# A change to a kernel

A Trainium2 kernel in raw Bass. Each change is traced through the code before it is run; then its result is given, and at the end why.

## The inputs

The reference program's inputs, by name, type and shape:

~~~text
x: float32 [8, 112, 256]
ctx_1024: float32 [8, 375, 256]
mask_Bx1xSxS2_bk1: bool [8, 1, 112, 375]
g_xattn: float32 [1]
g_ffn: float32 [1]
L0_xattn_Wq: float32 [256, 256]
L0_xattn_bq: float32 [256]
L0_xattn_Wk: float32 [256, 256]
L0_xattn_bk: float32 [256]
L0_xattn_Wv: float32 [256, 256]
L0_xattn_bv: float32 [256]
L0_xattn_Wo: float32 [256, 256]
L0_xattn_bo: float32 [256]
L0_ffn_W1: float32 [256, 64]
L0_ffn_b1: float32 [64]
L0_ffn_W2: float32 [64, 8]
L0_ffn_b2: float32 [8]
L0_ffn_Wa: float32 [8, 256, 1024]
L0_ffn_Wb: float32 [8, 1024, 256]
~~~

## The kernel

This version passes the check below. Parts that the changes do not touch are left out, as marked.

~~~python
from contextlib import ExitStack
import concourse.bass as bass
from concourse import mybir
F32 = mybir.dt.float32
F16 = mybir.dt.float16
BF16 = mybir.dt.bfloat16
U8 = mybir.dt.uint8
U32 = mybir.dt.uint32
ALU = mybir.AluOpType
ACT = mybir.ActivationFunctionType
AX = mybir.AxisListType
B, SQ, D, SK = 8, 112, 256, 375
NH, HD = 16, 16
DT = D // 128
KC = 3
CK = SK // KC
PAIRS = NH // 2
COUPLES = PAIRS // 2
HP = PAIRS // 2
QUAD = 4 * SQ
KROW = PAIRS * SK + 8
FF, NZ, RH, TOPK = 1024, 8, 64, 3
# ... lines 23 to 29 left out
CHUNK = 1024
PART = 512
PARTS = 8
NPART = NZ * PARTS
RING = 6
PRING = 5
ROUTES = ((0, B - 3), (B - 3, 3))
VC = HD + 1
ST_BANKS = (2, 3)
O_BANK = 5
MISC_BANKS, TAIL_BANKS = (4, 6, 7), (6, 7)
def parts_at(b, slot):
# ... lines 42 to 48 stand in the diff
    return range(0)
def there(b):
    return 0 <= b < B
def made(b):
    return b + 2 if b >= 0 else B
def slot_uses(b, slot):
    n, m, o = b + 1, made(b), b - 1
    every = (
        (("MX1", b), ("CX0", m), ("CX1", m), ("XT", m), ("OT", o), ("K0", m)),
        (("K1", m), ("Q", m), ("X2T", b - 2)),
        (("MX0", n), ("V0", n), ("ON", o)),
        (("V1", n), ("OP", o)),
# ... lines 61 to 67 stand in the diff
    "V0": lambda i: ("v_done", 2 * i + 1), "V1": lambda i: ("v_done", 2 * i + 2), "XT": lambda i: ("xt_done", i + 1),
    "X2T": lambda i: ("pooled_done", i + 1), "BO": lambda i: ("bo_ready", 1), "MX0": lambda i: ("ms_done", 2 * i + 1),
    "MX1": lambda i: ("ms_done", 2 * i + 2), "CX0": lambda i: ("cx0_done", i + 1),
    "CX1": lambda i: ("cx1_done", i + 1), "Q": lambda i: ("qlo_done", i + 1), "OT": lambda i: ("on_done", i + 1),
    "K0": lambda i: ("klo_done", 2 * i + 1), "K1": lambda i: ("klo_done", 2 * i + 2), "ON": lambda i: ("ot_done", i + 1),
# ... lines 73 to 75 left out
class Spare:
    def __init__(self):
        names = list(AHEAD)
        banks = [MISC_BANKS[i % len(MISC_BANKS)] for i in range(len(AHEAD))]
        for b in range(-1, B):
            for slot in range(4):
                for name in slot_uses(b, slot):
# ... lines 83 to 87 left out
        self.at = {name: i for i, name in enumerate(names)}
        self.names, self.banks = names, banks
    def bank(self, name):
        return self.banks[self.at[name]]
    def full(self, name):
        return self.at[name] + 1
# ... lines 94 to 99 left out
    def before(self, name):
        return self.freed(self.at[name], self.bank(name))
    def last(self, bank):
        return self.freed(len(self.names), bank)
class Steps:
    def __init__(self, eng, sem):
        self.eng, self.sem, self.n = eng, sem, 0
    def link(self, ins):
        ins.then_inc(self.sem, 1)
        self.n += 1
        self.eng.wait_ge(self.sem, self.n)
def need(eng, sem, n):
    if n > 0:
        eng.wait_ge(sem, n)
def flamingo_layer(nc, x, ctx, mask, g_xattn, g_ffn, Wq, bq, Wk, bk, Wv, bv, Wo, bo,
                   W1, b1, W2, b2, Wa, Wb, out):
    with ExitStack() as stack:
# ... lines 117 to 120 left out
        k_scr = nc.dram_tensor("k_scr", [B, DT, HD, 2, PAIRS, SK], F16).ap()
        q_scr = nc.dram_tensor("q_scr", [B, DT, 2, HD, PAIRS, SQ], F16).ap()
        r_scr = nc.dram_tensor("r_scr", [B, SQ, D], F32).ap()
        x2_scr = nc.dram_tensor("x2_scr", [B, 128, 2 * DT * SQ], F16).ap()
        wa = sb("wa", [128, NZ * 2 * DT * FF], F16)
        wb = sb("wb", [128, NZ * 2 * FT * D], F16)
        stage = sb("stage", [128, RING, PART])
        wqkvo = sb("wqkvo", [128, 4, DT, D])
        bq_c = sb("bq_c", [128, DT])
        bk_c = sb("bk_c", [128, DT])
        bv_c = sb("bv_c", [128, DT])
        bo_r = sb("bo_r", [128, D])
        w1_s = sb("w1_s", [128, DT, RH])
        w2_s = sb("w2_s", [RH, NZ])
        b1_c = sb("b1_c", [RH, 1])
        b2_r = sb("b2_r", [B, NZ])
        gates = sb("gates", [128, 2])
# ... lines 138 to 143 left out
        one = sb("one", [B, 1])
        ctx_s = sb("ctx_s", [CK, KC, D])
        ctxT = sb("ctxT", [128, DT, SK + 1])
        kst = sb("kst", [128, 2, PAIRS * SK], F16)
        qbd = sb("qbd", [128, 2, 2, PAIRS, SQ], F16)
        vp = sb("vp", [CK + 1, 2, KC, NH, VC])
        pT = sb("pT", [CK + 1, PRING, QUAD])
        mask_s = sb("mask_s", [SQ, SK], U8)
        maskb = sb("maskb", [KQ, 2, SK], BF16)
# ... lines 153 to 155 left out
        xa = sb("xa", [SQ, D])
        tT = sb("tT", [128, DT * SQ])
        xr = sb("xr", [SQ, 2, D])
        x2 = sb("x2", [SQ, D])
        rows = sb("rows", [SQ, D])
# ... lines 161 to 175 left out
        lg = sb("lg", [B, NZ])
        top = sb("top", [B, NZ])
        few = sb("few", [B, 5])
        nmx, zs, zr, ts, tr = (few[:, i:i + 1] for i in range(5))
        ez = sb("ez", [B, NZ])
        pz = sb("pz", [B, NZ])
        ptop = sb("ptop", [B, NZ])
        pidx = [sb("pidx0", [B, NZ], U32), sb("pidx1", [B, NZ], U32)]
# ... lines 184 to 189 left out
        guest = wb[:, (NZ - 1) * 4 * CHUNK:NZ * 4 * CHUNK]
        n_ctx, n_k = 2 * DT * (SK + 1), DT * 2 * SK
# ... lines 192 to 194 left out
        wq_in = wa[:, NZ * 4 * CHUNK - 2 * DT * D:NZ * 4 * CHUNK].bitcast(F32).rearrange("p (t n) -> p t n", t=DT)
        wq_p = wqkvo[:, 0, :, :].rearrange("p k (t i j) -> p (k t) i j", t=DT, i=HD)
        x2b = ctxT[:].rearrange("p a f -> p (a f)")[:, 0:2 * DT * SQ].bitcast(F16).rearrange("p (a f) -> p a f", a=2)
        kst_flat = kst[:].rearrange("p a f -> p (a f)")
        h_w = kst_flat[:, 0:2 * FT * SQ].bitcast(F32)
        wst3 = wqkvo[:, 0:3, :, :].rearrange("p n t d -> p (n t d)").bitcast(F16)
        wst1 = qbd[:, 0, :, :, :].rearrange("p e j f -> p (e j f)")[:, 0:CHUNK]
        ob = [kst_flat[0:SQ, 2 * FF + 2 * D * i:2 * FF + 2 * D * (i + 1)].bitcast(F32) for i in range(2)]
        rb = [xa[:], kst_flat[0:SQ, 2 * FF + 4 * D:2 * FF + 6 * D].bitcast(F32)]
        hT = stage[:].rearrange("p a f -> p (a f)")[:, 0:2 * FT * SQ].bitcast(F16).rearrange("p (a f) -> p a f", a=2)
        bank = stack.enter_context(nc.psum_tensor("bank", [128, 8, 512], F32))
# ... lines 206 to 212 stand in the diff
                 "mask_ready ln1_var ln1_rstd xn_done ln2_var ln2_rstd x2_done x2hi_done x2lo_done res_done pool_chain dve_step "
                 "h_act lg_done nmx_done e_done idx_done wdiag_done wbc_done idx_loaded "
                 "wst_done g1_done gelu_done hthi_done htlo_done g2_done y_done r_loaded0 r_loaded1 x2b_loaded0 x2b_loaded1 out_written0 out_written1").split()
        s = {n: sem(n) for n in names}
        k_written = [s["k_written0"], s["k_written1"]]
        kq_in = [[s["kq_in00"], s["kq_in01"]], [s["kq_in10"], s["kq_in11"]]]
        rq_in = [s["rq_in0"], s["rq_in1"]]
        xr_loaded = [s["xr_loaded0"], s["xr_loaded1"]]
        r_loaded = [s["r_loaded0"], s["r_loaded1"]]
# ... lines 222 to 227 stand in the diff
            return b * NH + 2 * p + e
        def view_w(ap):
            return ap.rearrange("(t p) n -> p t n", p=128)
        def spare_bank(name):
            return bank[:, spare.bank(name), :]
        def part_dst(k, hl):
            z, q = k // PARTS, k % PARTS
            t = wa if q < 4 else wb
            at = z * (4 * CHUNK) + hl * (2 * CHUNK) + (q % 4) * PART
# ... lines 237 to 242 stand in the diff
            def load_x(b):
                if there(b):
                    need(sp, s["xt_done"], b)
                    sp.dma_start(xa[:, :], x[b, :, :]).then_inc(s["x_loaded"], 16)
            def load_ctx(b):
                if there(b):
                    need(sp, s["cx1_done"], b)
                    need(sp, s["cx0_done"], b)
                    for lo, hi in ((0, SQ), (SQ, CK)):
                        sp.dma_start(ctx_s[lo:hi, :, :], ctx[b, :, :].rearrange("(c r) d -> r c d", r=CK)[lo:hi, :, :]).then_inc(s["ctx_loaded"], 16)
            def load_mask(b):
                if there(b):
                    need(sp, s["mask_ready"], b)
                    sp.dma_start(mask_s[:, :], mask[b, :, :]).then_inc(s["mask_loaded"], 16)
            def write_q(b):
                if there(b):
                    for a in range(2):
                        sp.wait_ge(s["qlo_done" if a else "qhi_done"], b + 1 if a else 2 * b + 2)
                        sp.dma_start(q_scr[b, :, a, :, :, :].rearrange("t i j f -> (i j) t f"),
                                     q_hl[:, :, a, :]).then_inc(s["q_written"], 16)
            def write_k(b, t):
                if there(b):
# ... lines 265 to 290 stand in the diff
                    need(sp, s["pe_st"], tile(b - 1, 2 * h + 2, 0))
                    sp.dma_start(rq[SQ:KQ, h, :, :, :].rearrange("c j g q -> c (j g q)"),
                                 ms[:, h, :, :].rearrange("r g q -> r (g q)")).then_inc(rq_in[h], 16)
            def load_parts(b, slot):
                for k in parts_at(b + (slot + 2) // 4, (slot + 2) % 4)[::2]:
                    z, q = k // PARTS, k % PARTS
                    i = k % RING
                    need(sp, s["lo_done"], k - RING + 2)
# ... lines 299 to 302 left out
                    else:
                        sp.dma_start(dst.rearrange("p a (f n) -> p (a f) n", n=D),
                                     Wb[z, (q - 4) * 256:(q - 2) * 256, :].rearrange("(f p) n -> p f n", p=128)).then_inc(part_loaded[i // 2], 16)
            def load_xr(b):
                if there(b):
                    need(sp, s["r_written"], b * 16 - 16)
                    sp.dma_start(xr[:, b % 2, :], x[b, :, :]).then_inc(xr_loaded[b % 2], 16)
            def store_r(b):
                if there(b):
                    sp.wait_ge(s["res_done"], b + 1)
                    sp.dma_start(r_scr[b, :, :], xr[:, b % 2, :]).then_inc(s["r_written"], 16)
            def store_x2(b):
                if there(b):
                    sp.wait_ge(s["x2lo_done"], b + 1)
                    sp.dma_start(x2_scr[b, :, :], x2T[:].rearrange("p a f -> p (a f)")).then_inc(s["x2_written"], 16)
            def load_r(b):
                sp.wait_ge(s["r_written"], b * 16 + 16)
                sp.dma_start(rb[b % 2], r_scr[b, :, :]).then_inc(r_loaded[b % 2], 16)
            def load_x2(b):
                sp.wait_ge(s["x2_written"], b * 16 + 16)
# ... lines 323 to 330 left out
            load_x(0)
            load_ctx(0)
            sp.dma_start(bk_c[:, :], bk.rearrange("(t p) -> p t", p=128), allow_slow_non_contiguous=True).then_inc(s["bk_loaded"], 16)
            for t in range(DT):
                sp.dma_start(bq_c[:, t:t + 1], bass.AP(bq.tensor, t * 128, [[1, HD], [HD, PAIRS], [1, 1]]), allow_slow_non_contiguous=True).then_inc(s["bq_loaded"], 16)
            load_mask(0)
# ... lines 337 to 371 stand in the diff
                write_q(m)
                move_max(n, 0)
                load_parts(b, 2)
                if b == B - 1:
                    store_index(0)
                    sp.wait_ge(s["xt_done"], B)
                    load_r(0)
# ... lines 379 to 386 stand in the diff
            load_xr(B - 1)
            store_r(B - 2)
            sp.wait_ge(s["pe_st"], tile(B, 0, 0))
# ... lines 390 to 406 left out
        def _(pool):
            g = nc.gpsimd
            chain = Steps(pool, s["pool_chain"])
# ... lines 410 to 416 left out
            def norm(ve_, nm_, rstd_, nmr_, ready, n, signal):
                pool.wait_ge(ready, n)
                chain.link(g.tensor_tensor(rstd_[:, :], ve_[:, :], half[0:SQ, :], ALU.pow))
                g.tensor_tensor(nmr_[:, :], nm_[:, :], rstd_[:, :], ALU.mult).then_inc(signal, 1)
            def norm1(b):
                if there(b):
                    norm(ve, nm, rstd, nmr, s["ln1_var"], b + 1, s["ln1_rstd"])
# ... lines 424 to 426 left out
            def add_bo(b):
                if there(b):
                    pool.wait_ge(s["bo_ready"], 1)
                    pool.wait_ge(xr_loaded[b % 2], 16 * (b // 2) + 16)
                    g.tensor_tensor(xr[:, b % 2, :], xr[:, b % 2, :], bo_r[0:SQ, :], ALU.add).then_inc(s["xr_ready"], 1)
            chain.link(g.memset(half[:, :], -0.5))
            chain.link(g.memset(ident[:, :], 0.0))
            g.affine_select(out=ident[:, :], in_=ident[:, :], compare_op=ALU.not_equal, fill=1.0,
                            base=0, pattern=[[-1, 128]], channel_multiplier=1).then_inc(s["ident_ready"], 1)
            norm1(0)
            pool.wait_ge(s["ident_ready"], 1)
            g.tensor_copy(rq[0:SQ, :, :, :, :].rearrange("p h j g f -> p (h j g) f"),
                          bass.AP(ident, 0, [[128, SQ], [0, 16], [1, SQ]])).then_inc(s["rq_ready"], 1)
            chain.link(g.memset(one[:, :], 1.0))
# ... lines 441 to 451 stand in the diff
                    for k in parts_at(b + (slot + 1) // 4, (slot + 1) % 4):
                        scale_part(k)
                    if slot == 0:
                        norm2(b - 2)
                    if slot == 2:
                        add_bo(b - 1)
                    if slot == 3:
# ... lines 459 to 470 stand in the diff
        @block.scalar
        def _(act):
            a = nc.scalar
            a.dma_start(wqkvo[:, 1, :, :], view_w(Wk)).then_inc(s["wk_loaded"], 16)
            a.dma_start(wq_in, view_w(Wq)).then_inc(s["wq_loaded"], 16)
            def exp_tile(b, g, c):
                if there(b):
                    t = tile(b, g, c)
# ... lines 479 to 485 stand in the diff
                    act.wait_ge(s["pe_pv"], b * COUPLES + COUPLES)
                    if b > 0:
                        full(act, ("OT", b - 1))
                    a.activation(o_sb[:, :], bank[:, O_BANK, 0:QUAD], ACT.Copy).then_inc(s["act_o"], 1)
            def xt_copy(b):
                if there(b):
                    name = ("XT", b)
# ... lines 493 to 499 left out
            def x2_hi(b):
                if there(b):
                    name = ("X2T", b)
                    full(act, name)
                    need(act, s["x2_written"], b * 16)
                    a.activation(x2T[:, 0, :], spare_bank(name)[:, 0:DT * SQ], ACT.Copy).then_inc(s["x2hi_done"], 1)
            def mask_bias(b):
                if there(b):
                    act.wait_ge(s["mask_loaded"], b * 16 + 16)
                    need(act, s["dve_max"], s1_no(b - 1, 0, 0))
                    need(act, s["pe_st"], tile(b - 1, 0, 0))
                    if b == 0:
                        act.wait_ge(s["zeroed"], 3)
                    a.activation(maskb[0:SQ, b % 2, 0:SK], mask_s[:, :], ACT.Copy, scale=MASKED).then_inc(s["mask_ready"], 1)
# ... lines 514 to 517 left out
            def normed2(b):
                if there(b):
                    act.wait_ge(s["ln2_rstd"], b + 1)
                    need(act, s["res_done"], b)
# ... lines 522 to 524 left out
            def v_copy(b, half_):
                if there(b):
                    name = ("V%d" % half_, b)
                    full(act, name)
                    c, n, rows_ = ((0, 2, CK), (2, 1, CK + 1))[half_]
                    at = (b % 2) * (KC * NH * VC) + c * (NH * VC)
                    if b == 0:
                        act.wait_ge(s["ones_ready"], 2)
                    a.activation(bass.AP(vp, at, [[2 * KC * NH * VC, rows_], [VC, n * NH], [1, HD]]),
                                 spare_bank(name)[0:rows_, 0:n * D].rearrange("p (h i) -> p h i", i=HD), ACT.Copy,
                                 scale=vsc[0:rows_, :]).then_inc(s["v_done"], 1)
            def tanh_gates():
                act.wait_ge(s["g_loaded"], 32)
                a.activation(tgate[:, :], gates[:, :], ACT.Tanh).then_inc(s["gates_ready"], 1)
                act.wait_ge(s["gates_ready"], 1)
                act.wait_ge(s["wo_loaded"], 16)
                wo = wqkvo[:, 3, :, :].rearrange("p t n -> p (t n)")
                a.activation(wo, wo, ACT.Copy, scale=tgate[:, 0:1]).then_inc(s["wo_scaled"], 1)
            def max_copy(b, h):
                if there(b):
                    name = ("MX%d" % h, b)
                    full(act, name)
                    need(act, rq_in[h], 16 * b)
                    a.activation(ms[:, h, :, :].rearrange("r g q -> r (g q)"),
                                 spare_bank(name).bitcast(BF16)[0:12, 0:2 * SQ], ACT.Copy).then_inc(s["ms_done"], 1)
            def cx_copy(b):
                if there(b):
                    name = ("CX0", b)
                    full(act, name)
                    a.activation(ctxTs[b % 2][:, 0, 0:SK], spare_bank(name)[:, 0:SK], ACT.Copy, accum_out=ctxTs[b % 2][:, 0, SK:SK + 1]).then_inc(s["cx0_done"], 1)
            def q_hi(b):
                if there(b):
                    name = ("Q", b)
                    full(act, name)
                    need(act, s["q_written"], b * 32)
                    for t in range(DT):
                        a.activation(q_hl[:, t, 0, :], spare_bank(name)[:, t * SQ:(t + 1) * SQ], ACT.Identity,
                                     bias=bq_c[:, t:t + 1]).then_inc(s["qhi_done"], 1)
            def k_hi(b, t):
                if there(b):
                    name = ("K%d" % t, b)
                    full(act, name)
                    need(act, k_written[t], b * 16)
                    a.activation(k_hl[:, t, 0, :], spare_bank(name)[:, 0:SK], ACT.Identity, bias=bk_c[:, t:t + 1]).then_inc(s["khi_done"], 1)
            def w_hi(k):
                if 0 <= k < NPART:
                    if k == NPART - PARTS // 2:
                        full(act, ("V1", B - 1))
                        act.wait_ge(k_written[0], 16 * B)
                        act.wait_ge(k_written[1], 16 * B)
                        act.wait_ge(s["q_written"], 32 * B)
                    act.wait_ge(s["scaled"], k + 1)
                    a.activation(part_dst(k, 0), stage[:, k % RING, :], ACT.Copy).then_inc(s["hi_done"], 1)
            def route_hidden(g):
                n = ROUTES[g][1]
                act.wait_ge(s["const_loaded"], 80)
                full(act, ("H", g))
                a.activation(h_s[:, 0:n], spare_bank(("H", g))[0:RH, 0:n], ACT.Tanh, bias=b1_c[:, :], scale=1.0 / SQ).then_inc(s["h_act"], 1)
# ... lines 583 to 587 left out
            cx_copy(0)
            xt_copy(0)
            act.wait_ge(s["wq_loaded"], 16)
            a.activation(wq_p[:, :, :, :], wq_in.rearrange("p k (t j i) -> p (k t) i j", t=DT, i=HD), ACT.Copy, scale=HD ** -0.5).then_inc(s["wq_scaled"], 1)
            act.wait_ge(s["bq_loaded"], 32)
            a.activation(bq_c[:, :], bq_c[:, :], ACT.Copy, scale=HD ** -0.5).then_inc(s["wq_scaled"], 1)
# ... lines 594 to 601 stand in the diff
            k_hi(1, 0)
            k_hi(1, 1)
            xt_copy(1)
            q_hi(1)
            mask_bias(1)
            for b in range(-1, B):
# ... lines 608 to 611 left out
                cx_copy(m)
# ... lines 613 to 615 left out
                for k in parts_at(b, 0):
                    w_hi(k)
# ... lines 618 to 623 left out
                q_hi(m)
                for k in parts_at(b, 1):
                    w_hi(k)
# ... lines 627 to 635 left out
                for k in parts_at(b, 2):
                    w_hi(k)
                exp_tile(b, 3, 0)
                exp_tile(b, 3, 1)
# ... lines 640 to 650 stand in the diff
                act.wait_ge(s["wbc_done"], 1 if u // TOPK < ROUTES[1][0] else 2)
                need(act, s["g2_done"], u - 1)
                for hf in range(2):
                    act.wait_ge(s["g1_done"], 2 * u + hf + 1)
                    need(act, s["htlo_done"], 2 * u - 1 + hf)
# ... lines 656 to 660 left out
            act.wait_ge(s["lo_done"], NPART)
# ... lines 662 to 679 left out
        def _(dve):
            v = nc.vector
            st = Steps(dve, s["dve_step"])
            def row_max(b, p):
                if there(b):
                    if p == 0:
                        dve.wait_ge(s["mask_ready"], b + 1)
                    if p % HP == 0 and b > 0:
                        full(dve, ("MX%d" % (p // HP), b - 1))
                    for e in range(2):
                        dve.wait_ge(s["pe_s1"], s1_no(b, p, e) + 1)
                        v.tensor_tensor_reduce(out=bank[0:SQ, e, 0:SK], in0=bank[0:SQ, e, 0:SK], in1=maskb[0:SQ, b % 2, 0:SK],
                                               scale=-1.0, scalar=FLOOR, op0=ALU.add, op1=ALU.min,
                                               accum_out=peaks[:, p // 2, TOP, p % 2 * 2 + e:p % 2 * 2 + e + 1]).then_inc(s["dve_max"], 1)
            def less_upper(to, of, g):
                st.link(v.tensor_reduce(peaks[:, g:g + 2, NEG, :], uppers[:, g:g + 2, of, :, 1:2], AX.X, ALU.add, negate=True))
                return v.tensor_reduce(peaks[:, g:g + 2, to, :], bass.AP(peaks, (g * 4 + of) * 4, [[COUPLES * 16, SQ], [16, 2], [1, 4], [(NEG - of) * 4, 2]]),
                                       AX.X, ALU.add)
            def split_max(b, h):
                if there(b):
                    dve.wait_ge(s["dve_max"], s1_no(b, 4 * h + 4, 0))
                    need(dve, s["on_done"], b - 1)
                    st.link(less_upper(MID, TOP, 2 * h))
                    less_upper(LOW, MID, 2 * h).then_inc(s["parts_done"], 1)
            def layernorm_stats(src, stat_, mv_, ve_, nm_, ready):
                st.link(v.bn_stats(stat_[:, :], src))
                st.link(v.bn_aggr(mv_[:, :], stat_[:, :]))
                st.link(v.tensor_scalar(nm_[:, :], mv_[:, 0:1], -1.0, None, ALU.mult))
# ... lines 708 to 712 left out
            def cx_copy(b):
                if there(b):
                    name = ("CX1", b)
                    full(dve, name)
                    if b == 0:
                        dve.wait_ge(s["ident_ready"], 1)
                    src = spare_bank(name)[:, 0:SK]
                    v.tensor_tensor_reduce(out=ctxTs[b % 2][:, 1, 0:SK], in0=src, in1=bass.AP(half, 0, [[1, 128], [0, SK]]), scale=-2.0, scalar=0.0, op0=ALU.mult, op1=ALU.add,
                                           accum_out=ctxTs[b % 2][:, 1, SK:SK + 1]).then_inc(s["cx1_done"], 1)
# ... lines 722 to 726 left out
            def q_lo(b):
                if there(b):
                    name = ("Q", b)
                    dve.wait_ge(s["qhi_done"], 2 * b + 2)
                    for t in range(DT):
                        ins = v.scalar_tensor_tensor(out=q_hl[:, t, 1, :], in0=spare_bank(name)[:, t * SQ:(t + 1) * SQ], scalar=bq_c[:, t:t + 1],
                                                     in1=q_hl[:, t, 0, :], op0=ALU.add, op1=ALU.subtract)
                    ins.then_inc(s["qlo_done"], 1)
            def o_rows(b):
                if there(b):
# ... lines 737 to 740 left out
                    st.link(v.reciprocal(peaks[:, :, NEG, :].rearrange("q g (j o) -> q g j o", o=1), src[:, :, :, HD:HD + 1]))
                    ins = v.tensor_tensor(bass.AP(rows, 0, [[D, SQ], [2 * HD, COUPLES], [HD, 2], [D // 2, 2], [1, HD]]),
                                          src.rearrange("q g (a e) i -> q g a e i", e=2)[:, :, :, :, 0:HD],
                                          bass.AP(peaks, NEG * 4, [[COUPLES * 16, SQ], [16, COUPLES], [2, 2], [1, 2], [0, HD]]), ALU.mult)
                    ins.then_inc(s["on_done"], 1)
            def residual(b):
                if there(b):
# ... lines 748 to 750 left out
                    v.tensor_tensor(xr[:, b % 2, :], spare_bank(name)[0:SQ, 0:D], xr[:, b % 2, :], ALU.add).then_inc(s["yo_done"], 1)
# ... lines 752 to 765 left out
            def route_logits(g):
                n = ROUTES[g][1]
                full(dve, ("L", g))
                v.tensor_tensor(lg[0:n, :], spare_bank(("L", g))[0:n, 0:NZ], b2_r[0:n, :], ALU.add).then_inc(s["lg_done"], 1)
                dve.wait_ge(s["lg_done"], g + 1)
                st.link(v.max(top[0:n, :], lg[0:n, :]))
                v.tensor_scalar(nmx[0:n, :], top[0:n, 0:1], -1.0, None, ALU.mult).then_inc(s["nmx_done"], 1)
            def route_top(g):
                n = ROUTES[g][1]
                dve.wait_ge(s["e_done"], g + 1)
                st.link(v.reciprocal(zr[0:n, :], zs[0:n, :]))
                st.link(v.tensor_scalar(pz[0:n, :], ez[0:n, :], zr[0:n, :], None, ALU.mult))
                st.link(v.max(ptop[0:n, :], pz[0:n, :]))
                v.max_index(pidx[g][0:n, :], ptop[0:n, :], pz[0:n, :]).then_inc(s["idx_done"], 1)
                st.link(v.tensor_reduce(ts[0:n, :], ptop[0:n, 0:TOPK], AX.X, ALU.add))
                st.link(v.reciprocal(tr[0:n, :], ts[0:n, :]))
                st.link(v.tensor_scalar(wz[0:n, :], ptop[0:n, 0:TOPK], tr[0:n, :], None, ALU.mult))
                v.tensor_tensor(wdiag[0:n, 0:n, :], bass.AP(wz, 0, [[TOPK, n], [0, n], [1, TOPK]]),
                                bass.AP(ident, 0, [[128, n], [1, n], [0, TOPK]]), ALU.mult).then_inc(s["wdiag_done"], 1)
# ... lines 785 to 788 left out
            def copy_weights(u):
                if u == ROUTES[1][0] * TOPK:
                    dve.wait_ge(s["idx_loaded"], 32)
                e = dve.value_load(idx_row[0:1, u:u + 1], min_val=0, max_val=NZ - 1)
                need(dve, s["g1_done"], 2 * u)
                v.tensor_copy(wst3, wa[:, bass.ds(e * (4 * CHUNK), 3 * CHUNK)]).then_inc(s["wst_done"], 1)
                v.tensor_copy(wst1, wa[:, bass.ds(e * (4 * CHUNK) + 3 * CHUNK, CHUNK)]).then_inc(s["wst_done"], 1)
            v.memset(qbd[:].rearrange("p a e j f -> p (a e j f)"), 0.0).then_inc(s["zeroed"], 1)
            ln1_stats(0)
# ... lines 798 to 815 stand in the diff
                row_max(n, 0)
                cx_copy(m)
                row_max(n, 1)
# ... lines 819 to 826 left out
                q_lo(m)
# ... lines 828 to 837 left out
                if b == B - 1:
                    dve.wait_ge(s["idx_loaded"], 16)
                    dve.wait_ge(s["hi_done"], NPART)
                    dve.wait_ge(s["lo_done"], NPART)
                    full(dve, ("V1", B - 1))
                    dve.wait_ge(s["pe_st"], tile(B - 1, 0, 0))
                    copy_weights(0)
                residual(o)
                if b == 0:
                    dve.wait_ge(s["const_loaded"], 80)
                    dve.wait_ge(s["gates_ready"], 1)
                    full(dve, ("BO", 0))
                    v.scalar_tensor_tensor(out=bo_r[0:SQ, :], in0=bo_r[0:SQ, :], scalar=tgate[0:SQ, 0:1], in1=spare_bank(("BO", 0))[0:SQ, 0:D],
# ... lines 851 to 862 left out
            def put_out(b):
                dve.wait_ge(s["g2_done"], TOPK * b + TOPK)
                dve.wait_ge(r_loaded[b % 2], 16 * (b // 2) + 16)
                need(dve, out_written[b % 2], 16 * (b // 2))
                v.scalar_tensor_tensor(out=ob[b % 2], in0=bank[0:SQ, 4 + b % 2, 0:D], scalar=tf_w[0:SQ, :], in1=rb[b % 2],
# ... lines 868 to 894 left out
        def _(pe):
            T = nc.tensor
            wk_s, wv_s, wo_s = (wqkvo[:, n, :, :] for n in range(1, 4))
# ... lines 898 to 901 left out
                return spare_bank(name)
            def use_full(ins):
                ins.then_inc(s["misc_full"], 1)
# ... lines 905 to 911 stand in the diff
                                 start=True, stop=True).then_inc(s["pe_s1"], 1)
            def st_tile(b, g, c):
                if there(b):
                    t = tile(b, g, c)
                    need(pe, s["act_exp"], t - len(ST_BANKS) + 1)
                    o = bank[:, ST_BANKS[t % len(ST_BANKS)], 0:QUAD]
                    w = 128 if c < KC - 1 else CK
                    if c == 0:
                        pe.wait_ge(rq_in[g // 2], 16 * b + 16)
                    T.matmul(o[0:w, :].rearrange("k (j q) -> k j q", j=4), maskb[0:KQ, b % 2, c * CK:c * CK + w], rq[0:KQ, g // 2, :, g % 2, :],
                             start=True, stop=False)
                    for i in range(2):
                        p = 2 * g + i
                        ins = T.matmul(o[0:w, i * 2 * SQ:(i + 1) * 2 * SQ].rearrange("k (e q) -> k e q", e=2),
                                       kst[:, b % 2, p * SK + c * CK:p * SK + c * CK + w], qbd[:, b % 2, :, p, :],
                                       start=False, stop=(i == 1))
                    ins.then_inc(s["pe_st"], 1)
            def pv(b, g):
                if there(b):
                    pe.wait_ge(s["act_exp"], tile(b, g, 2) + 1)
                    if b == 0 and g == 0:
                        pe.wait_ge(s["zeroed"], 2)
                    if g == 0:
                        pe.wait_ge(s["v_done"], 2 * b + 2)
                        need(pe, s["act_o"], b)
                    for c in range(KC):
                        k = CK + (c == KC - 1)
                        for j in range(4):
                            h = (j % 2) * PAIRS + 2 * g + j // 2
                            ins = T.matmul(bank[32 * j:32 * j + VC, O_BANK, g * SQ:(g + 1) * SQ], vp[0:k, b % 2, c, h, :],
                                           pT[0:k, tile(b, g, c) % PRING, j * SQ:(j + 1) * SQ], start=(c == 0), stop=(c == KC - 1))
                    ins.then_inc(s["pe_pv"], 1)
            def ctx_t(name, b, t):
# ... lines 945 to 947 left out
                for c in range(KC):
                    ins = T.transpose(m[:, c * CK:(c + 1) * CK], ctx_s[:, c, t * 128:(t + 1) * 128], ident[0:CK, 0:CK])
                use_full(ins)
            def k_proj(name, b, t):
# ... lines 952 to 955 left out
                for kt in range(DT):
                    ins = T.matmul(m[:, 0:SK], wk_s[:, kt, t * 128:(t + 1) * 128], ctxTs[b % 2][:, kt, 0:SK], start=(kt == 0), stop=(kt == DT - 1))
                use_full(ins)
            def v_proj(name, b, half_):
                pe.wait_ge(s["wv_loaded"], 16)
                m = use(name)
                for c in ((0, 1), (2,))[half_]:
                    k = CK + (c == KC - 1)
                    for kt in range(DT):
                        ins = T.matmul(m[0:k, (c % 2) * D:(c % 2 + 1) * D], ctxTs[b % 2][:, kt, c * CK:c * CK + k], wv_s[:, kt, :],
# ... lines 966 to 973 left out
            def q_proj(name, b):
                pe.wait_ge(s["wq_scaled"], 1)
# ... lines 976 to 982 left out
            def bv_out(name, b):
                pe.wait_ge(s["bv_loaded"], 16)
# ... lines 985 to 1008 left out
            def o_proj(name, b):
# ... lines 1010 to 1012 left out
                for t in range(DT):
                    ins = T.matmul(m[0:SQ, 0:D], tT[:, t * SQ:(t + 1) * SQ], wo_s[:, t, :], start=(t == 0), stop=(t == DT - 1))
# ... lines 1015 to 1021 left out
            def route_h(name, g):
                b0, n = ROUTES[g]
                pe.wait_ge(s["const_loaded"], 80)
                pe.wait_ge(s["pooled_done"], b0 + n)
                m = use(name)
                for t in range(DT):
                    ins = T.matmul(m[0:RH, 0:n], w1_s[:, t, :], pooled[:, t, b0:b0 + n], start=(t == 0), stop=(t == DT - 1))
                use_full(ins)
            def route_l(name, g):
# ... lines 1031 to 1033 left out
                use_full(T.matmul(m[0:n, 0:NZ], h_s[:, 0:n], w2_s[:, :], start=True, stop=True))
            def route_w(name, g):
# ... lines 1036 to 1038 left out
                use_full(T.matmul(m[:, 0:n * TOPK], bass.AP(one, 0, [[1, n], [0, 128]]), wdiag[0:n, :, :].rearrange("p a b -> p (a b)")[:, 0:n * TOPK],
                                  start=True, stop=True))
            def put(name):
# ... lines 1042 to 1044 left out
                elif kind in ("K0", "K1"):
                    k_proj(name, i, int(kind[1]))
                elif kind in ("CX0", "CX1"):
# ... lines 1048 to 1050 left out
                else:
                    {"XT": x_t, "X2T": x2_t, "BO": bv_out, "Q": q_proj, "OT": o_t, "ON": o_back,
                     "OP": o_proj, "H": route_h, "L": route_l, "W": route_w}[kind](name, i)
            pe.wait_ge(s["ident_ready"], 1)
            for name in AHEAD:
# ... lines 1056 to 1063 stand in the diff
                    first = [u for u in uses if u[0] in ("MX0", "MX1", "CX0", "CX1")]
                    for name in first:
                        put(name)
                    st_tile(b, slot, 2)
                    s1(b + 1, 2 * slot + 1)
# ... lines 1069 to 1072 left out
            pe.wait_ge(s["hi_done"], NPART)
            pe.wait_ge(s["lo_done"], NPART)
            def zone(u):
                return pe.value_load(idx_row[0:1, u:u + 1], min_val=0, max_val=NZ - 1)
# ... lines 1077 to 1079 left out
            def g1(u):
# ... lines 1081 to 1083 left out
                if u < 2:
                    pe.wait_ge(s["dve_max"] if u == 0 else s["act_exp"], s1_no(B, 0, 0) if u == 0 else tile(B, 0, 0))
                need(pe, s["gelu_done"], 2 * u - 2)
# ... lines 1087 to 1095 left out
            def g2(u, e):
                b, k = u // TOPK, u % TOPK
                if k == 0:
                    need(pe, s["y_done"], b - 1)
# ... lines 1100 to 1103 left out
                o = bank[0:SQ, 4 + b % 2, 0:D]
                for f in range(FT):
                    if f % 4 == 0:
                        pe.wait_ge(s["htlo_done"], u * 2 + f // 4 + 1)
                    for hs, ws in ((0, 0), (0, 1), (1, 0)):
                        ins = T.matmul(o, hT[:, u % 2, hs * FT * SQ + f * SQ:hs * FT * SQ + (f + 1) * SQ],
                                       wb[:, bass.ds(e * (4 * CHUNK) + ws * (2 * CHUNK) + f * D, D)],
# ... lines 1111 to 1146 left out
~~~

## The check

Each version is built for the chip and then run in the instruction-level simulator with its race detector on. The run must end, and the outputs must be finite and agree with the reference within bounds. A version can fail by a data race, a semaphore race, a deadlock, NaN or inf, wrong values, a read of memory that it has not written, or a refusal by the build. The simulator fills memory that was never written with NaN and refuses most reads of bytes that still belong to an earlier tile.

## Change 1, to the kernel above

~~~diff
--- before.py
+++ after.py
@@ -42,7 +42,7 @@
     at = 0
     for i in range(-1, B):
         for j in range(4):
-            n = min(2 if (i, j) >= (-1, 2) else 0, NPART - at)
+            n = min(2 if (i, j) >= (-1, 3) else 0, NPART - at)
             if (i, j) == (b, slot):
                 return range(at, at + n)
             at += n
@@ -61,7 +61,7 @@
     )
     more = {(B - 2, 3): ("H", 0), (B - 1, 0): ("L", 0), (B - 1, 2): ("W", 0), (0, 3): ("BO", 0)}.get((b, slot))
     return [u for u in every[slot] if there(u[1])] + ([more] if more else [])
-AHEAD = (("CX0", 0), ("CX1", 0), ("XT", 0), ("K0", 0), ("K1", 0), ("Q", 0),
+AHEAD = (("CX0", 0), ("CX1", 0), ("XT", 0), ("K0", 0), ("Q", 0), ("K1", 0),
          ("CX0", 1), ("CX1", 1), ("K0", 1), ("K1", 1), ("XT", 1), ("Q", 1))
 TAIL = {0: ("OT", B - 1), 1: ("X2T", B - 2), 2: ("ON", B - 1), 3: ("OP", B - 1), 5: ("X2T", B - 1), 7: ("H", 1), 8: ("L", 1), 11: ("W", 1)}
 FREED = {
@@ -206,7 +206,7 @@
         spare = Spare()
         names = ("wk_loaded wq_loaded wv_loaded wo_loaded bk_loaded bq_loaded bv_loaded const_loaded g_loaded "
                  "ident_ready rq_ready ones_ready zeroed gates_ready wq_scaled wo_scaled bo_ready tfw_done x_loaded ctx_loaded mask_loaded xr_loaded0 xr_loaded1 "
-                 "k_written0 k_written1 q_written kq_in00 kq_in01 kq_in10 kq_in11 r_written x2_written "
+                 "k_written0 k_written1 q_written kq_in00 kq_in01 kq_in10 kq_in11 kq_first0 kq_first1 r_written x2_written "
                  "part_loaded0 part_loaded1 part_loaded2 scaled hi_done lo_done "
                  "pe_s1 pe_st pe_pv misc_full dve_max act_exp act_o parts_done ms_done rq_in0 rq_in1 xr_ready "
                  "v_done xt_done pooled_done cx0_done cx1_done qhi_done qlo_done khi_done klo_done on_done ot_done yo_done "
@@ -222,6 +222,8 @@
         x2b_loaded = [s["x2b_loaded0"], s["x2b_loaded1"]]
         out_written = [s["out_written0"], s["out_written1"]]
         part_loaded = [s["part_loaded%d" % i] for i in range(RING // 2)]
+        def kq_sem(b, h):
+            return s["kq_first%d" % b] if b < 2 and h == 1 else kq_in[b % 2][h]
         def tile(b, g, c):
             return (b * COUPLES + g) * KC + c
         def s1_no(b, p, e):
@@ -237,6 +239,26 @@
             return t[:, at:at + PART]
         def full(eng, name):
             eng.wait_ge(s["misc_full"], spare.full(name))
+        def read_q(eng, b, h):
+            if there(b):
+                eng.wait_ge(s["q_written"], b * 32 + 32)
+                need(eng, s["pe_st"], tile(b - 2, 2 * h + 2, 0))
+                need(eng, s["dve_max"], s1_no(b - 2, 4 * h + 4, 0))
+                run = PAIRS * SQ
+                for e in range(2):
+                    eng.dma_start(qbd[64 * e:64 * e + 64, b % 2, e, HP * h:HP * h + HP, :].rearrange("p j f -> p (j f)"),
+                                 bass.AP(q_scr.tensor, (b * DT + e) * (HD * 2 * run) + HP * h * SQ,
+                                         [[run, 2 * HD], [0, 2], [1, HP * SQ]])).then_inc(kq_sem(b, h), 16)
+        def read_k(eng, b, h):
+            if there(b):
+                need(eng, s["pe_st"], tile(b - 2, 2 * h + 2, 0))
+                need(eng, s["dve_max"], s1_no(b - 2, 4 * h + 4, 0))
+                for e in range(2):
+                    eng.wait_ge(k_written[e], b * 16 + 16)
+                    for i in range(2):
+                        eng.dma_start(kst[64 * e + 32 * i:64 * e + 32 * i + 32, b % 2, HP * h * SK:HP * (h + 1) * SK],
+                                     bass.AP(k_scr.tensor, (b * DT + e) * (HD * 2 * PAIRS * SK) + HP * h * SK,
+                                             [[PAIRS * SK, HD * 2], [1, HP * SK]])).then_inc(kq_sem(b, h), 16)
         block = stack.enter_context(nc.Block())
         @block.sync
         def _(sp):
@@ -265,26 +287,6 @@
                     sp.wait_ge(s["klo_done"], b * 2 + t + 1)
                     sp.dma_start(k_scr[b, t, :, :, :, :].rearrange("i a j f -> j i a f"),
                                  k_hl[:, t, :, :]).then_inc(k_written[t], 16)
-            def read_q(b, h):
-                if there(b):
-                    sp.wait_ge(s["q_written"], b * 32 + 32)
-                    need(sp, s["pe_st"], tile(b - 2, 2 * h + 2, 0))
-                    need(sp, s["dve_max"], s1_no(b - 2, 4 * h + 4, 0))
-                    run = PAIRS * SQ
-                    for e in range(2):
-                        sp.dma_start(qbd[64 * e:64 * e + 64, b % 2, e, HP * h:HP * h + HP, :].rearrange("p j f -> p (j f)"),
-                                     bass.AP(q_scr.tensor, (b * DT + e) * (HD * 2 * run) + HP * h * SQ,
-                                             [[run, 2 * HD], [0, 2], [1, HP * SQ]])).then_inc(kq_in[b % 2][h], 16)
-            def read_k(b, h):
-                if there(b):
-                    need(sp, s["pe_st"], tile(b - 2, 2 * h + 2, 0))
-                    need(sp, s["dve_max"], s1_no(b - 2, 4 * h + 4, 0))
-                    for e in range(2):
-                        sp.wait_ge(k_written[e], b * 16 + 16)
-                        for i in range(2):
-                            sp.dma_start(kst[64 * e + 32 * i:64 * e + 32 * i + 32, b % 2, HP * h * SK:HP * (h + 1) * SK],
-                                         bass.AP(k_scr.tensor, (b * DT + e) * (HD * 2 * PAIRS * SK) + HP * h * SK,
-                                                 [[PAIRS * SK, HD * 2], [1, HP * SK]])).then_inc(kq_in[b % 2][h], 16)
             def move_max(b, h):
                 if there(b):
                     sp.wait_ge(s["ms_done"], 2 * b + h + 1)
@@ -337,35 +339,30 @@
             load_ctx(1)
             load_x(1)
             write_k(0, 0)
+            write_q(0)
             write_k(0, 1)
-            write_q(0)
-            for h in range(2):
-                read_k(0, h)
-                read_q(0, h)
-            sp.dma_start(wqkvo[:, 2, :, :], view_w(Wv)).then_inc(s["wv_loaded"], 16)
-            load_mask(1)
+            read_q(sp, 0, 0)
+            read_k(sp, 0, 0)
+            load_ctx(2)
             write_k(1, 0)
             write_k(1, 1)
+            load_x(2)
             write_q(1)
-            for h in range(2):
-                read_k(1, h)
-                read_q(1, h)
+            load_mask(1)
+            read_k(sp, 1, 0)
+            read_q(sp, 1, 0)
             for b in range(-1, B):
                 n, m, o = b + 1, made(b), b - 1
                 if n > 1:
-                    read_k(n, 1)
-                    read_q(n, 1)
+                    read_k(sp, n, 1)
+                    read_q(sp, n, 1)
                 move_max(b, 1)
                 load_parts(b, 0)
                 load_xr(o)
-                load_ctx(b + 3)
-                load_x(b + 3)
+                if b >= 0:
+                    load_ctx(m + 1)
+                    load_x(m + 1)
                 load_mask(m)
-                if b == -1:
-                    sp.dma_start(wqkvo[:, 3, :, :], view_w(Wo)).then_inc(s["wo_loaded"], 16)
-                    sp.dma_start(bv_c[:, :], bv.rearrange("(t p) -> p t", p=128), allow_slow_non_contiguous=True).then_inc(s["bv_loaded"], 16)
-                    sp.dma_start(gates[:, 0:1], bass.AP(g_xattn.tensor, 0, [[0, 128], [1, 1]])).then_inc(s["g_loaded"], 16)
-                    sp.dma_start(gates[:, 1:2], bass.AP(g_ffn.tensor, 0, [[0, 128], [1, 1]])).then_inc(s["g_loaded"], 16)
                 load_parts(b, 1)
                 write_k(m, 0)
                 write_k(m, 1)
@@ -379,8 +376,8 @@
                     sp.wait_ge(s["misc_full"], spare.full(("V1", B - 1)))
                     load_x2(0)
                     load_x2(1)
-                read_k(m, 0)
-                read_q(m, 0)
+                read_k(sp, m, 0)
+                read_q(sp, m, 0)
                 load_parts(b, 3)
                 store_r(b - 2)
                 store_x2(b - 2)
@@ -441,11 +438,28 @@
             chain.link(g.memset(vsc[:, :], 1.0))
             g.affine_select(out=vsc[:, :], in_=vsc[:, :], compare_op=ALU.not_equal, fill=TINY,
                             base=-CK, pattern=[[0, 1]], channel_multiplier=1).then_inc(s["ones_ready"], 1)
-            norm1(1)
-            pool.wait_ge(s["zeroed"], 4)
+            g.dma_start(wqkvo[:, 2, :, :], view_w(Wv)).then_inc(s["wv_loaded"], 16)
+            chain.link(g.memset(vp[:].rearrange("p a c h i -> p (a c h i)"), 1.0))
             sums = vp[:, :, KC - 1, :, HD]
             g.affine_select(out=sums, in_=sums, compare_op=ALU.not_equal, fill=SK * TINY,
                             base=-CK, pattern=[[0, 2], [0, NH]], channel_multiplier=1).then_inc(s["ones_ready"], 1)
+            pool.wait_ge(s["ones_ready"], 2)
+            g.memset(pT[96:CK + 1, :, :], 1.0).then_inc(s["ones_ready"], 1)
+            pool.wait_ge(s["ones_ready"], 3)
+            norm1(1)
+            read_k(pool, 0, 1)
+            read_q(pool, 0, 1)
+            g.dma_start(wqkvo[:, 3, :, :], view_w(Wo)).then_inc(s["wo_loaded"], 16)
+            g.dma_start(bv_c[:, :], bv.rearrange("(t p) -> p t", p=128), allow_slow_non_contiguous=True).then_inc(s["bv_loaded"], 16)
+            g.dma_start(gates[:, 0:1], bass.AP(g_xattn.tensor, 0, [[0, 128], [1, 1]])).then_inc(s["g_loaded"], 16)
+            g.dma_start(gates[:, 1:2], bass.AP(g_ffn.tensor, 0, [[0, 128], [1, 1]])).then_inc(s["g_loaded"], 16)
+            read_k(pool, 1, 1)
+            read_q(pool, 1, 1)
+            g.dma_start(bo_r[:, :], bass.AP(bo.tensor, 0, [[0, 128], [1, D]])).then_inc(s["const_loaded"], 16)
+            g.dma_start(w1_s[:, :, :], W1.rearrange("(t p) n -> p t n", p=128)).then_inc(s["const_loaded"], 16)
+            g.dma_start(w2_s[:, :], W2).then_inc(s["const_loaded"], 16)
+            g.dma_start(b1_c[:, :], b1.rearrange("(p o) -> p o", o=1), allow_slow_non_contiguous=True).then_inc(s["const_loaded"], 16)
+            g.dma_start(b2_r[:, :], bass.AP(b2.tensor, 0, [[0, B], [1, NZ]])).then_inc(s["const_loaded"], 16)
             for b in range(-1, B):
                 for slot in range(4):
                     ks = parts_at(b, slot)
@@ -459,12 +473,6 @@
                         norm1(b + 3)
                     for k in ks:
                         lo_part(k)
-                    if (b, slot) == (-1, 3):
-                        g.dma_start(bo_r[:, :], bass.AP(bo.tensor, 0, [[0, 128], [1, D]])).then_inc(s["const_loaded"], 16)
-                        g.dma_start(w1_s[:, :, :], W1.rearrange("(t p) n -> p t n", p=128)).then_inc(s["const_loaded"], 16)
-                        g.dma_start(w2_s[:, :], W2).then_inc(s["const_loaded"], 16)
-                        g.dma_start(b1_c[:, :], b1.rearrange("(p o) -> p o", o=1), allow_slow_non_contiguous=True).then_inc(s["const_loaded"], 16)
-                        g.dma_start(b2_r[:, :], bass.AP(b2.tensor, 0, [[0, B], [1, NZ]])).then_inc(s["const_loaded"], 16)
             norm2(B - 2)
             add_bo(B - 1)
             norm2(B - 1)
@@ -479,7 +487,7 @@
                     act.wait_ge(s["pe_st"], t + 1)
                     need(act, s["pe_pv"], (t - PRING) // KC + 1)
                     if t == 0:
-                        act.wait_ge(s["zeroed"], 5)
+                        act.wait_ge(s["ones_ready"], 3)
                     a.activation(pT[0:CK, t % PRING, :], bank[0:CK, ST_BANKS[t % len(ST_BANKS)], 0:QUAD], ACT.Exp).then_inc(s["act_exp"], 1)
             def o_copy(b):
                 if there(b):
@@ -594,8 +602,8 @@
             act.wait_ge(s["wq_scaled"], 2)
             act.wait_ge(s["bk_loaded"], 16)
             k_hi(0, 0)
+            q_hi(0)
             k_hi(0, 1)
-            q_hi(0)
             cx_copy(1)
             mask_bias(0)
             normed(1)
@@ -640,11 +648,14 @@
                 exp_tile(b, 3, 2)
                 mask_bias(m)
                 v_copy(n, 1)
-                for k in parts_at(b, 3):
-                    w_hi(k)
+                if b >= 0:
+                    for k in parts_at(b, 3):
+                        w_hi(k)
                 normed(b + 3)
                 if b == -1:
                     tanh_gates()
+                    for k in parts_at(b, 3):
+                        w_hi(k)
                 if b == B - 2:
                     route_hidden(0)
             def hidden(u):
@@ -798,18 +809,15 @@
             v.memset(bank[:, O_BANK, :], 0.0).then_inc(s["zeroed"], 1)
             v.memset(maskb[96:KQ, :, :], 1.0).then_inc(s["zeroed"], 1)
             cx_copy(0)
-            dve.wait_ge(s["wq_scaled"], 2)
             dve.wait_ge(s["bk_loaded"], 16)
             k_lo(0, 0)
+            dve.wait_ge(s["wq_scaled"], 2)
+            q_lo(0)
             k_lo(0, 1)
-            q_lo(0)
+            cx_copy(1)
             ln1_stats(1)
-            cx_copy(1)
-            v.memset(vp[:].rearrange("p a c h i -> p (a c h i)"), 1.0).then_inc(s["zeroed"], 1)
             k_lo(1, 0)
             k_lo(1, 1)
-            v.memset(pT[96:CK + 1, :, :], 1.0).then_inc(s["zeroed"], 1)
-            dve.wait_ge(s["zeroed"], 5)
             q_lo(1)
             for b in range(-1, B):
                 n, m, o = b + 1, made(b), b - 1
@@ -905,7 +913,7 @@
             def s1(b, p):
                 if there(b):
                     if p % HP == 0:
-                        pe.wait_ge(kq_in[b % 2][p // HP], 96 * (b // 2 + 1))
+                        pe.wait_ge(kq_sem(b, p // HP), 96 * (b // 2 + (b < 2 or p < HP)))
                     for e in range(2):
                         need(pe, s["dve_max"], s1_no(b, p, e) - 1)
                         T.matmul(bank[0:SQ, e, 0:SK], qbd[:, b % 2, e, p, :], kst[:, b % 2, p * SK:(p + 1) * SK],
@@ -1056,8 +1064,12 @@
                 put(name)
             for b in range(-1, B):
                 for slot in range(4):
-                    st_tile(b, slot, 0)
-                    s1(b + 1, 2 * slot)
+                    if (b, slot) == (0, 0):
+                        s1(1, 0)
+                        st_tile(0, 0, 0)
+                    else:
+                        st_tile(b, slot, 0)
+                        s1(b + 1, 2 * slot)
                     st_tile(b, slot, 1)
                     pv(b if slot else b - 1, (slot - 1) % COUPLES)
                     uses = slot_uses(b, slot)
~~~

### Trace

1. The hunks, in order.
 - `parts_at`: first weight parts move from (-1,2) to (-1,3).
 - `AHEAD`: `("Q", 0)` goes before `("K1", 0)`; banks 6 and 7 of `bank`.
 - `names`: adds `kq_first0`, `kq_first1`; `kq_sem` selects them.
 - `read_q`, `read_k`: take an engine; write `qbd`, `kst`.
 - SP preamble and loop: new order; h=1 reads of batches 0 and 1 and the Wv, Wo, bv and gate loads leave.
 - Pool: memsets `vp` and `pT`, takes those DMAs; the constant loads move ahead of its loop.
 - ACT: wait on `ones_ready` 3, q before the second k, `tanh_gates` before `w_hi` at b=-1.
 - DVE: two memsets and the `zeroed` 5 wait leave; q_lo and cx_copy(1) move up.
 - PE: new `s1` wait; at (0,0) `s1(1, 0)` precedes `st_tile(0, 0, 0)`.

2. Do all 64 parts still fit? Slot (-1,3) takes 0,1; (0,0) takes 2,3; (3,3) takes 32,33; (7,2) is slot number 31 and takes 62,63. All 64 are placed and (7,3) is empty. SP's `load_parts(-1, 1)` fetches the pair at k=0, Pool scales at (-1,2), ACT runs `w_hi(0)` at (-1,3). The three offsets call the same function, so they stay aligned. `w_hi(60)` moves to (7,1) and keeps its waits on V1, `k_written` and `q_written` before writing `guest`.

3. The last parts now finish one slot later, while DVE at b=7 waits `s["hi_done"], NPART` before `copy_weights(0)` and `residual(6)`. Is there a cycle? ACT's `w_hi(62)` and `w_hi(63)` stand before `exp_tile(7,3,0)`. Pool's slot 2 runs `add_bo(6)`, needing `xr_loaded[0]` at 64. `load_xr(6)` needs `r_written` 80, the stores of batches 0 to 4; SP reached `store_r(4)` at b=6. `norm2(5)` needs residual 5, done at b=6. None of these needs residual 6. ACT lines 627 to 635 and DVE lines 828 to 837 are left out, so a dependency inside them cannot be excluded from the page; the printed lines show no cycle.

4. `AHEAD` banks cycle 4, 6, 7. CX0(0) 4, CX1(0) 6, XT(0) 7, K0(0) 4, Q(0) 6, K1(0) 7, CX0(1) 4, CX1(1) 6, K0(1) 7, K1(1) 4, XT(1) 6, Q(1) 7. Releases needed: Q(0) needs `cx1_done` 1, K1(0) `xt_done` 1, CX0(1) `klo_done` 1, CX1(1) `qlo_done` 1, K0(1) `klo_done` 2, Q(1) `klo_done` 3. DVE now runs k_lo(0,0), q_lo(0), k_lo(0,1), cx_copy(1), which supplies `klo_done` 1, `qlo_done` 1 and `klo_done` 2 in that order. ACT runs k_hi(0,0), q_hi(0), k_hi(0,1), cx_copy(1), consistent with it. The last occupants of the three banks are the same as before, so the loop starts from the same bank state.

5. Does any preamble wait close a ring? DVE's cx_copy(1) needs CX1(1), hence `ctx` 1, loaded after `cx0_done` 1 and `cx1_done` 1. Then `ln1_stats(1)` needs `load_x(1)`, behind `xt_done` 1. Pool's `norm1(1)` follows, ACT's `normed(1)` follows it, then k_hi(1,*), xt_copy(1), q_hi(1). SP's `load_ctx(2)` needs cx counts of 2, `load_x(2)` needs `xt_done` 2, `write_q(1)` needs `qhi_done` 4 and `qlo_done` 2. XT(1) comes before Q(1) on PE and xt_copy(1) before q_hi(1) on ACT, so `load_x(2)` before `write_q(1)` is no trap. `load_mask(1)` needs `mask_ready` 1, which ACT gives before `normed(1)`. No ring.

6. Does moving `load_ctx` and `load_x` skip a batch? Preamble loads 0, 1, 2. In the loop b=0 gives m+1=3, b=5 gives m+1=8, rejected by `there`. Batches 3 to 7 follow at b=0 to 4. Every batch is loaded once, with the same buffer-release waits.

7. Key semaphores. One read_k plus one read_q issues 4+2 DMAs, 96 counts. For b=0, 1 and h=1 they go to `kq_first0` or `kq_first1`, and PE waits 96*(0+1)=96. For b=2, h=1 it waits 96*1 on `kq_in[0][1]`, whose first increments are SP's for batch 2. For b=7, h=1 it waits 96*3 after batches 3, 5, 7. For h=0 it waits 96*(b//2+1), with every batch counted. Two issuing engines never feed one of these semaphores.

8. Can Pool's waits be met by later DMAs, since issue order is not completion order? `q_written` 32 is needed by `read_q(pool, 0, 1)`. SP itself passes `q_written` 32 in `read_q(sp, 0, 0)` before issuing `write_q(1)`. Likewise `k_written` 16 is passed in `read_k(sp, 0, 0)` before `write_k(1, 0)`. For batch 1 SP passes 32 and 64 in its own h=0 reads before batch 2 is written. The Trainium skill's page on DMA warns that two DMAs in flight on one semaphore can fill each other's counts. The two `write_q` DMAs share one, but the wait is for their sum, so it closes.

9. Is `qbd`'s zeroing ordered before Pool's DMA into it? The DVE memset stands before q_lo(0) in DVE's in-order queue; `write_q(0)` waits `qlo_done`; Pool waits `q_written`. Reuse for batch 2, h=1 waits `pe_st` tile(0,4,0)=12 and `dve_max` 16, and PE consumed `kq_first0` first. Closed for `kst` as well.

10. `vp` and `pT` on Pool. Both are SBUF, so the engine may write them. `chain.link` waits for the `vp` memset before `affine_select` rewrites `sums`, which also meets the warning on Pool cores not being ordered. That select makes `ones_ready` 2 and `v_copy(0)` waits 2. The `pT[96:CK + 1]` memset is issued only after 2 and makes 3; the first exp waits 3. Row 125 of `pT` reaches PE through `act_exp`. PE's `zeroed` 2 and ACT's 3 are still supplied by DVE's remaining memsets of `qbd`, `O_BANK` and `maskb`; the printed waits for 4 and 5 are all gone.

11. Does dropping DVE's `zeroed` 5 wait expose a read? Of what it covered, printed DVE lines do not read `vp` and `pT`, and `row_max` reads `maskb` only after `mask_ready`, which ACT gives after `zeroed` 3. `q_lo(0)` reads the scaled `bq_c` only after `wq_scaled` 2, and `k_lo(0, 0)` reads only `bk_c`, loaded under `bk_loaded`.

12. DMAs moved to Pool do not cast or transpose; the Trainium skill allows plain transfers from GpSimd. `wv_loaded`, `wo_loaded`, `bv_loaded`, `g_loaded` 32 and `const_loaded` 80 keep their totals. ACT's `tanh_gates` at b=-1 needs Wo and gates, which Pool issues before its loop. Pool's `norm1(2)` precedes `lo_part(0)`, so ACT's `normed(2)` before `w_hi(0)` is no cycle.

13. At (0,0) `s1(1, 0)` needs `kq_in[1][0]` 96 and `dve_max` 15, then 16. The reads are in SP's preamble with no PE loop wait, since tile(-1,2,0) is negative. The row maxima of batch 0 belong to b=-1 and depend on no st tile. Then `st_tile(0, 0, 0)` runs with its own `rq_in` wait.

14. Nothing printed breaks. The riskiest new access is Pool's DMA into `qbd` and `kst` for h=1, closed by `pe.wait_ge(kq_sem(b, p // HP), ...)` and the `q_written` and `k_written` waits. What remains open is a hang at b=7 in left-out lines. The forecast is a pass.

Verdict before the run: it passes the check (chance of passing: 79 in 100).

### Result

The version passed the check. It also gave the right result on a Trainium2 chip.

## Why change 1 passed

A near version failed with a data race:

~~~text
RaceCondition: Serialization hazard (Pool instruction with Q7 core 0 writing SBUF partitions 96-111 then Pool instruction with Q7 core 6 writing SBUF partitions 96-111): the earlier instruction is Pool instruction #18 and engine Pool is only synchronized with Pool instructions through #17 when the current instruction issues; two Q7 cores both reading, or both writing, the same 16 SBUF partitions at the same time can corrupt data and hang the Pool engine (seen on trn2 hardware). Make the Pool engine wait for the earlier instruction's completion before it issues the current one.
Earlier instruction:
[cut]
~~~

From that version to this one (the hunks that bear on the fault; 5 others are left out):

~~~diff
--- before.py
+++ after.py
@@ -444,4 +446,5 @@
             pool.wait_ge(s["ones_ready"], 2)
             g.memset(pT[96:CK + 1, :, :], 1.0).then_inc(s["ones_ready"], 1)
+            pool.wait_ge(s["ones_ready"], 3)
             norm1(1)
             read_k(pool, 0, 1)
~~~

The change could most easily have broken on the Pool engine, between `g.memset(pT[96:CK + 1, :, :], 1.0)` and `norm1(1)`. The memset starts at partition 96, so counted from its operand core 0 writes 96-111. The next printed Pool compute is norm's `tensor_tensor` with `half[0:SQ, :]`, 112 partitions from 0, where core 6 has 96-111.

The rule comes from the message: two Q7 cores both writing the same 16 partitions can corrupt data and hang the engine, although the buffers differ. The Trainium skill's GPSIMD page gives the basis: consecutive Pool instructions are no barrier between cores. `pool.wait_ge(s["ones_ready"], 3)` holds `norm1(1)` until the memset completes. The near version lacks that line, and its message shows core 0 then core 6 on 96-111. Likely #18 is the memset and the second instruction is the `pow`; the message is cut.

On the memset's other side, `pool.wait_ge(s["ones_ready"], 2)` separates it from the select on `sums`. The old kernel memset `pT` on DVE, so this pair did not exist.

In this version `kq_sem` keeps Pool and SP from feeding the same `kq_in[...][1]`. Five other hunks between the two versions are not printed, so whether the near version shared it is not shown.

The trace in hindsight. The forecast was right. The trace closed most risks: step 7 shows that the key semaphores are not shared between issuing engines, and steps 8 and 9 order the moved DMAs. It missed the place that decided the near version. Step 10 orders the `pT` memset after count 2 and before the first exp, but never asks which cores the memset and `norm1(1)` use, nor cites Pool's own wait for 3. Step 14 ranked the `qbd` and `kst` DMAs as riskiest instead. Step 3's freedom from a cycle at the last batch rested on left-out lines; the pass settles that doubt for the checked run.

To carry over. When a compute instruction whose operand starts at a partition other than 0 moves to Pool, count its cores from that start and check for a completion wait or an explicit drain between it and each other Pool instruction that, with another core, writes the same 16 partitions that it writes or reads the same 16 partitions that it reads, even in a different buffer.
